# A change to a kernel

A Trainium2 kernel in raw Bass. Each change is traced through the code before it is run; then its result is given, and at the end why.

## The inputs

From the reference program:

~~~python
kernel_name = 'mk_perceiver_d2_seqx_r4_81c5ff'
~~~

The reference program's inputs, by name, type and shape:

~~~text
x: float32 [16, 64, 256]
ctx_1024: float32 [16, 1601, 256]
mask_BxS2_if0: int32 [16, 1601]
L0_xattn_Wk: float32 [256, 256]
L0_xattn_bk: float32 [256]
L0_xattn_Wv: float32 [256, 256]
L0_xattn_bv: float32 [256]
L0_xattn_Wq: float32 [256, 256]
L0_xattn_bq: float32 [256]
L0_xattn_Woff: float32 [80, 256]
L0_xattn_boff: float32 [80]
L0_xattn_Wo: float32 [256, 256]
L0_xattn_bo: float32 [256]
L0_attn_Wq: float32 [256, 256]
L0_attn_bq: float32 [256]
L0_attn_Wk: float32 [256, 256]
L0_attn_bk: float32 [256]
L0_attn_Wv: float32 [256, 256]
L0_attn_bv: float32 [256]
L0_attn_Wo: float32 [256, 256]
L0_attn_bo: float32 [256]
L0_attn_layerscale: float32 [256]
L0_ffn_router_scale: float32 [256]
L0_ffn_router_w: float32 [256, 8]
L0_ffn_gating_w: float32 [8, 2, 512, 256]
L0_ffn_linear_w: float32 [8, 512, 256]
L0_ffn_per_expert_scale: float32 [8]
L1_xattn_Wq: float32 [256, 1024]
L1_xattn_Wk: float32 [256, 1024]
L1_xattn_Wv: float32 [256, 1024]
L1_xattn_Wk_ip: float32 [256, 1024]
L1_xattn_Wv_ip: float32 [256, 1024]
L1_xattn_Wo: float32 [1024, 256]
L1_xattn_bo: float32 [256]
L1_attn_in_proj_w: float32 [512, 256]
L1_attn_conv_w: float32 [256, 4]
L1_attn_conv_b: float32 [256]
L1_attn_x_proj_w: float32 [33, 256]
L1_attn_A_log: float32 [256, 16]
L1_attn_D_param: float32 [256]
L1_attn_out_proj_w: float32 [256, 256]
L1_ffn_router_w: float32 [32, 256]
L1_ffn_router_bias: float32 [32]
L1_ffn_gate_w: float32 [32, 128, 256]
L1_ffn_up_w: float32 [32, 128, 256]
L1_ffn_down_w: float32 [32, 256, 128]
L1_ffn_sgate_w: float32 [512, 256]
L1_ffn_sup_w: float32 [512, 256]
L1_ffn_sdown_w: float32 [256, 512]
~~~

## The kernel

This version passes the check below. Parts that the changes do not touch are left out, as marked.

~~~python
import math
from contextlib import ExitStack
import concourse.bass as bass
from concourse import mybir
ALU = mybir.AluOpType
ACT = mybir.ActivationFunctionType
F32 = mybir.dt.float32
F32R = mybir.dt.float32r
I32 = mybir.dt.int32
AX = mybir.AxisListType.X
BANK = 512
P = 128
D = 256
C = D // P
NB, S = 16, 64
T = NB * S
NT = T // P
M = 1601
EPS = 1e-5
H0, HD0, NK = 16, 16, 5
PAIRS0 = H0 // 2
PK = PAIRS0 * NK
LOW, HIGH = 96, 1569
WN = LOW + M - HIGH
NWIN = 13
MPAD = NWIN * WN
# ... lines 27 to 37 left out
NS, KC = 16, 4
NPAR = 2 * NS + 1
E1, TOP1 = 32, 4
GROUPS = E1 // HC
SMALL = {}
# ... lines 43 to 45 left out
    ("boff", PK), ("bq", C), ("bk", C), ("rscale", C), ("pes", E0), ("rw0", C * E0),
    ("convw", C * KC), ("convb", C), ("alog", C * NS), ("dpar", C), ("rw1", C * E1), ("rb1", E1),
):
# ... lines 49 to 57 stand in the diff
    return ap.unsqueeze(dim).broadcast(dim, n)
def small(k, name):
    a, n = SMALL[name] if name in SMALL else EARLY[name]
    return (k.small if name in SMALL else k.early)[:, a:a + n]
# ... lines 62 to 68 left out
def norm_stage(nc, k, tag, clear=False, load=None):
    with ExitStack() as ctx:
        stats = ctx.enter_context(nc.sbuf_tensor(f"stats_{tag}", [P, NT, 6], F32))
        moments = ctx.enter_context(nc.sbuf_tensor(f"moments_{tag}", [P, NT, 2], F32))
        var_eps = ctx.enter_context(nc.sbuf_tensor(f"var_eps_{tag}", [P, NT], F32))
        rstd = ctx.enter_context(nc.sbuf_tensor(f"rstd_{tag}", [P, NT], F32))
        xn = ctx.enter_context(nc.sbuf_tensor(f"xn_{tag}", [P, NT, D], F32))
        turned = ctx.enter_context(nc.psum_tensor(f"turned_{tag}", [P, NT, BANK], F32))
        stats_done = ctx.enter_context(nc.semaphore(f"stats_done_{tag}"))
        moments_done = ctx.enter_context(nc.semaphore(f"moments_done_{tag}"))
        eps_added = ctx.enter_context(nc.semaphore(f"eps_added_{tag}"))
        rstd_done = ctx.enter_context(nc.semaphore(f"rstd_done_{tag}"))
        normed = ctx.enter_context(nc.semaphore(f"normed_{tag}"))
        tile_turned = ctx.enter_context(nc.semaphore(f"tile_turned_{tag}"))
        block = ctx.enter_context(nc.Block())
        if clear:
            @block.sync
            def _(sp):
                clear_semaphores(nc, sp)
        if load is not None:
            @block.sync
            def _(sp):
                load(sp)
# ... lines 92 to 105 left out
        def _(pool):
            pool.wait_ge(eps_added, 1)
            nc.gpsimd.tensor_tensor(rstd[:], var_eps[:], k.minus_half[:, 0:1].broadcast_to([P, NT]),
                                    ALU.pow).then_inc(rstd_done, 1)
        @block.tensor
        def _(pe):
            for t in range(NT):
                pe.wait_ge(normed, t + 1)
                for c in range(C):
                    last = nc.tensor.transpose(turned[:, t, c * P:(c + 1) * P], xn[:, t, c * P:(c + 1) * P], k.ident)
                last.then_inc(tile_turned, 1)
        @block.scalar
        def _(act):
            for t in range(NT):
                act.wait_ge(tile_turned, t + 1)
                nc.scalar.activation(k.h_t[:, :, t * P:(t + 1) * P],
                                     turned[:, t, 0:D].rearrange("p (c n) -> p c n", c=C), ACT.Copy)
def load_stage(nc, k, src):
    with ExitStack() as ctx:
# ... lines 125 to 136 left out
        block = ctx.enter_context(nc.Block())
        @block.sync
        def _(sp):
            sp.dma_start(mask_i[:], src["mask"]).then_inc(mask_in, 16)
            sp.dma_start(k.x[:], src["x"].rearrange("(t p) d -> p t d", p=P)).then_inc(rest_in, 16)
            sp.dma_start(k.small[:], src["small"]).then_inc(small_in, 16)
            sp.dma_start(k.rows[:], src["rows"]).then_inc(rest_in, 16)
            sp.dma_start(k.early[:], src["early"]).then_inc(rest_in, 16)
            sp.dma_start(k.bo1[:], src["bo1"]).then_inc(rest_in, 16)
            sp.wait_ge(rest_in, 64)
# ... lines 147 to 164 left out
        def _(pe):
            pe.wait_ge(len_step, 4)
            pe.wait_ge(consts_set, 1)
            nc.tensor.matmul(spread[:], k.ones[0:NB, :], diag[:], start=True, stop=True).then_inc(len_spread, 1)
def positions_stage(nc, k, src):
    with ExitStack() as ctx:
        def sb(name, shape, dt=F32):
            return ctx.enter_context(nc.sbuf_tensor(name, shape, dt))
        def sem(name):
            return ctx.enter_context(nc.semaphore(name))
# ... lines 175 to 188 left out
        side_done = sem("row_step")
        flag_summed = sem("flag_summed")
        block = ctx.enter_context(nc.Block())
# ... lines 192 to 197 stand in the diff
            for e in range(C):
                for g in range(2):
                    for c in range(C):
# ... lines 201 to 213 left out
            nc.tensor.matmul(flag_ps[:], far_any[:], k.ones[:, 0:1], start=True, stop=True).then_inc(flag_summed, 1)
        @block.scalar
        def _(act):
            for e in range(C):
                for g in range(2):
                    act.wait_ge(q_done, 2 * e + g + 1)
                    nc.scalar.activation(k.q0[:, e, g * 512:(g + 1) * 512], q_ps[:, e, g, :], ACT.Identity,
                                         bias=small(k, "bq")[:, e:e + 1]).then_inc(q_kept, 1)
        @block.vector
        def _(dve):
            def rep(ap):
                return ap.unsqueeze(1).broadcast_to([P, NB, PK])
# ... lines 226 to 273 left out
def near_attention(nc, k, src, ctx):
    def sb(name, shape, dt=F32):
        return ctx.enter_context(nc.sbuf_tensor(name, shape, dt))
    def ps(name, shape):
        return ctx.enter_context(nc.psum_tensor(name, shape, F32))
    def sem(name):
        return ctx.enter_context(nc.semaphore(name))
    wk, wv, w_in = k.wk0, k.wv0, k.wkv0_in
# ... lines 282 to 288 left out
    turned = sb("turned0", [P, 2, 512])
# ... lines 290 to 295 left out
    attn = sb("attn0", [P, PK])
    kept = sb("kept", [P, C, 2, S])
    kv_ps = ps("kv_ps", [P, 512])
    s_ps = ps("s_ps", [P, 2, 512])
    w_ps = ps("w_ps", [P, 2, 512])
    o_ps = ps("o_ps", [P, C, P])
    win_in = [sem(f"win_in{s}") for s in range(2)]
    kv_done, kv_kept, q_masked = sem("kv_done"), sem("kv_kept"), sem("q_masked")
    scored, dist_done, dist_abs, tent_done = sem("scored"), sem("dist_done"), sem("dist_abs"), sem("tent_done")
# ... lines 305 to 308 left out
    SOFT = 4
# ... lines 310 to 313 left out
    block = ctx.enter_context(nc.Block())
# ... lines 315 to 342 left out
            nc.tensor.matmul(kv_ps[:, C * WN:C * WN + D], k.ones[0:1, :], k.row("bv0"), start=False,
                             stop=True).then_inc(kv_done, 1)
# ... lines 345 to 502 left out
def far_attention(nc, k, src):
    with ExitStack() as ctx:
        def sb(name, shape, dt=F32):
            return ctx.enter_context(nc.sbuf_tensor(f"far_{name}", shape, dt))
        def ps(name, shape):
            return ctx.enter_context(nc.psum_tensor(f"far_{name}", shape, F32))
        def sem(name):
            return ctx.enter_context(nc.semaphore(f"far_{name}"))
        wk, wv, w_in = k.wk0, k.wv0, k.wkv0_in
# ... lines 512 to 516 left out
        turned = sb("turned", [P, 2, 512])
        part, score, shifted, weight, attn = (sb(n, [P, PK]) for n in ("part", "score", "shifted", "weight", "attn"))
        top, total, inv = (sb(n, [P, PAIRS0]) for n in ("top", "total", "inv"))
        kept, out_part, out_sum = sb("kept", [P, C, 2, S]), sb("out_part", [P, C, S]), sb("out_sum", [P, C, S])
        k_ps, v_ps, s_ps = ps("k_ps", [P, C, WN]), ps("v_ps", [P, D]), ps("s_ps", [P, 2, BANK])
        w_ps, o_ps = ps("w_ps", [P, 2, BANK]), ps("o_ps", [P, C, P])
        win_in, win2_in = sem("win_in"), sem("win2_in")
        k_done, k_kept, q_masked, scored = sem("k_done"), sem("k_kept"), sem("q_masked"), sem("scored")
# ... lines 525 to 527 left out
        attn_done, v_done, v_kept, dist2, dist2_abs, tent2_done = (
            sem(n) for n in ("attn_done", "v_done", "v_kept", "dist2", "dist2_abs", "tent2_done"))
        share_done, turned_done, turned_kept, out_done, masked, out_step, out_added, batch_out = (
            sem(n) for n in ("share_done", "turned_done", "turned_kept", "out_done", "masked", "out_step",
                             "out_added", "batch_out"))
        block = ctx.enter_context(nc.Block())
# ... lines 534 to 573 left out
                    nc.tensor.matmul(v_ps[:], k.ones[0:1, :], k.row("bv0"), start=False, stop=True).then_inc(v_done, 1)
# ... lines 575 to 639 left out
        def _(dve):
# ... lines 641 to 648 left out
            with dve.Fori(0, NB) as b:
                def scores(j, n):
# ... lines 651 to 662 left out
                def outputs(j, n):
# ... lines 664 to 669 left out
                    nc.vector.tensor_tensor(
                        kept[:], o_ps[:].rearrange("p c (r q) -> p c r q", r=2),
                        small(k, "mask2").unsqueeze(1).unsqueeze(3).broadcast_to([P, C, 2, S]),
                        ALU.mult).then_inc(masked, 1)
                    dve.wait_ge(masked, n + 2)
                    nc.vector.tensor_tensor(out_part[:], kept[:, :, 0, :], kept[:, :, 1, :],
                                            ALU.add).then_inc(out_step, 1)
                    dve.wait_ge(out_step, n + 1)
                    dve.wait_ge(out_added, n + (b + 1))
                    nc.vector.tensor_tensor(out_sum[:], out_sum[:], out_part[:], ALU.add).then_inc(out_added, 1)
                windows(dve, b, scores)
                at = b * 5
                dve.wait_ge(score_done, b * (NWIN + 1) + (NWIN + 1))
                nc.vector.tensor_reduce(top[:], paired(score), AX, ALU.max).then_inc(soft, 1)
                dve.wait_ge(soft, at + 1)
                nc.vector.tensor_tensor(paired(shifted), paired(score), by_pair(top), ALU.subtract).then_inc(shift, 1)
# ... lines 686 to 688 left out
                nc.vector.tensor_reduce(total[:], paired(weight), AX, ALU.add).then_inc(soft, 1)
                dve.wait_ge(soft, at + 2)
                nc.vector.reciprocal(inv[:], total[:]).then_inc(soft, 1)
                dve.wait_ge(soft, at + 3)
# ... lines 693 to 696 left out
                nc.vector.tensor_copy(k.ctx_t[:, :, bass.ds(b * S, S)], out_sum[:]).then_inc(soft, 1)
                dve.wait_ge(soft, at + 5)
                nc.vector.memset(out_sum[:], 0.0).then_inc(out_added, 1)
def local_attention(nc, k, src):
    far = nc.values_load(k.far_count[0:1, 0:1], min_val=0, max_val=1 << 23)
    with nc.If(far < 1):
        with ExitStack() as ctx:
# ... lines 704 to 733 stand in the diff
        block = ctx.enter_context(nc.Block())
        @block.sync
        def _(sp):
            sp.dma_start(out.rearrange("(t p) d -> p t d", p=P), k.x[:]).then_inc(stored, 16)
            sp.wait_ge(stored, 16)
def self_attention(nc, k, src):
# ... lines 740 to 881 stand in the diff
    with ExitStack() as ctx:
        def sb(name, shape, dt=F32):
            return ctx.enter_context(nc.sbuf_tensor(f"{name}_r{layer}", shape, dt))
        def sem(name):
            return ctx.enter_context(nc.semaphore(f"{name}_r{layer}"))
# ... lines 887 to 896 left out
        squared, w_scaled, logits_done = sem("squared"), sem("w_scaled"), sem("logits_done")
        rms_in, rms_done, step, shift_done, exp_done = (sem(x) for x in ("rms_in", "rms_done", "step", "shift", "exp"))
        padded, maxed, cut, marked_done = sem("padded"), sem("maxed"), sem("cut"), sem("marked")
        block = ctx.enter_context(nc.Block())
        @block.scalar
        def _(act):
            if layer == 0:
                nc.scalar.activation(square[:], k.h_t[:], ACT.Square).then_inc(squared, 1)
            experts_w.first_hi(act, k.h_t)
            act.wait_ge(shift_done, 1)
            nc.scalar.activation(weight[:], shifted[:], ACT.Exp).then_inc(exp_done, 1)
        @block.gpsimd
        def _(pool):
            experts_w.first_lo(pool)
            if layer == 0:
                pool.wait_ge(rms_in, 1)
                nc.gpsimd.tensor_tensor(rms[:], mean_sq[:], k.minus_half[:, 0:1].broadcast_to([P, NT]),
                                        ALU.pow).then_inc(rms_done, 1)
# ... lines 915 to 998 left out
        def sb(name, shape, dt=F32):
            return scope.enter_context(nc.sbuf_tensor(f"{name}_w{layer}", shape, dt))
        def sem(name):
            return scope.enter_context(nc.semaphore(f"{name}_w{layer}"))
# ... lines 1003 to 1008 left out
        self.h_t = [sb(f"h_{part}", [P, C, T], F32R) for part in ("hi", "lo")]
# ... lines 1010 to 1064 left out
        def sb(name, shape, dt=F32):
            return ctx.enter_context(nc.sbuf_tensor(f"{name}_e{layer}", shape, dt))
        def parts(name, shape):
            return [sb(f"{name}_hi", shape, F32R), sb(f"{name}_lo", shape, F32R)]
        def bank(name, n):
            return [ctx.enter_context(nc.psum_tensor(f"{name}{j}_e{layer}", [P, BANK], F32)) for j in range(n)]
        def sem(name):
            return ctx.enter_context(nc.semaphore(f"{name}_e{layer}"))
# ... lines 1073 to 1075 left out
        g_ps, u_ps, y_ps = bank("g_ps", 2), bank("u_ps", 2), bank("y_ps", 4)
        up_done, gate_done, y_done = sem("up_done"), sem("gate_done"), sem("y_done")
        gated = sem("gated")
        hidden_hi = sem("hidden_hi")
        hidden_split = sem("hidden_split")
        x_added = sem("x_added")
        first_added = sem("first_added")
        block = ctx.enter_context(nc.Block())
# ... lines 1084 to 1088 left out
        def _(sp):
            with sp.Fori(1, GROUPS_ALL) as g:
                sp.wait_ge(w.up_split, g * C)
                w.load(sp, g)
            if then is not None:
                then.load_first(sp)
# ... lines 1095 to 1228 left out
        self.i, self.each, self.split_each, self.at, self.splits = i, uses_per_tile // 2, splits_per_tile, at, splits
    def place(self, back=0):
        at = self.at - back
# ... lines 1232 to 1240 left out
    half = (M + 1) // 2
# ... lines 1242 to 1259 left out
        def sb(name, shape, dt=F32):
            return scope.enter_context(nc.sbuf_tensor(name, shape, dt))
        self.nc, self.src = nc, src
# ... lines 1263 to 1280 left out
def cross_attention(nc, k, src, first):
# ... lines 1282 to 1284 left out
    SCALE = HD1 ** -0.5
    TXT_EVEN = TXT + TXT % 2
    with ExitStack() as ctx:
        def sb(name, shape, dt=F32):
            return ctx.enter_context(nc.sbuf_tensor(name, shape, dt))
        def ps(name, shape):
            return ctx.enter_context(nc.psum_tensor(name, shape, F32))
        def sem(name):
            return ctx.enter_context(nc.semaphore(name))
        staged, wk, wq = first.staged, first.wk, first.wq
        wo = first.w_shared[:].rearrange("p (h d) -> p h d", h=PAIRS1)
# ... lines 1296 to 1303 left out
        bias = [sb(f"bias1{s}", [P, 2]) for s in range(2)]
# ... lines 1305 to 1307 left out
        ot = sb("ot1", [P, 4, P])
        head_out = sb("head_out", [P, PAIRS1, P])
        s_ps = ps("s1_ps", [P, 4, BANK])
        t_ps = [ps(f"t1_ps{j}", [P, BANK]) for j in range(2)]
        txt_ps, img_ps = ps("txt_ps", [P, BANK]), ps("img_ps", [P, BANK])
        wq_in, wk_in, wv_in, wo_in = first.wq_in, first.wk_in, sem("wv1_in"), sem("wo1_in")
        queried, projected = sem("queried"), sem("projected")
        piece_in, hi_done, ct_split, cn_split = first.piece_in, first.hi_done, first.ct_split, sem("cn_split")
        scored, topped, bias_done, exp_done = sem("scored1"), sem("topped1"), sem("bias1_done"), sem("exp1_done")
# ... lines 1317 to 1322 left out
        block = ctx.enter_context(nc.Block())
# ... lines 1324 to 1426 left out
            def turn(ring, g):
                bank = use(ring, True)
                for j in range(1 if g == 0 else 4):
                    blk = 0 if g == 0 else 4 * (g - 1) + j
                    first, width = (0, TXT) if g == 0 else (TXT + blk * IBLK, IBLK)
                    last = nc.tensor.transpose(t_ps[bank][0:width, j * P:(j + 1) * P],
                                               prob[:, first:first + width], k.ident)
                last.then_inc(t_done[bank], 1)
# ... lines 1435 to 1526 left out
        def keep(eng, copy, ring, out, rows=P, cols=BANK):
# ... lines 1528 to 1530 left out
        def keep_hi(act, ring, out, rows=P, cols=BANK):
# ... lines 1532 to 1534 left out
        def keep_lo(dve, ring, out, hi, rows=P, cols=BANK):
# ... lines 1536 to 1647 left out
def scan_layer(nc, k, src):
    HALF = T // 2
    HB = NB // 2
    with ExitStack() as outer:
        def keep(name, shape, dt=F32):
# ... lines 1653 to 1661 left out
        gated = keep("gated_y", [P, C, T])
        w_out_in = outer.enter_context(nc.semaphore("w_out_in"))
        with ExitStack() as ctx:
# ... lines 1665 to 1667 left out
            ps = ctx.enter_context(nc.psum_tensor("xz_ps", [P, 2 * C, 2, BANK], F32))
            proj_in = ctx.enter_context(nc.semaphore("proj_in"))
            projected = ctx.enter_context(nc.semaphore("projected"))
# ... lines 1671 to 1675 left out
            def _(sp):
                sp.dma_start(w_in_proj[:], src["win"]).then_inc(proj_in, 16)
                sp.dma_start(w_out[:], src["wout"]).then_inc(w_out_in, 16)
# ... lines 1679 to 1721 left out
        with ExitStack() as ctx:
# ... lines 1723 to 1733 left out
            exp_done = ctx.enter_context(nc.semaphore("exp_a_done"))
# ... lines 1735 to 1737 left out
            def _(sp):
                sp.dma_start(w_par[:], src["wpar"]).then_inc(par_in, 16)
# ... lines 1740 to 1784 left out
            def sb(name, shape):
                return ctx.enter_context(nc.sbuf_tensor(name, shape, F32))
            def sem(name):
                return ctx.enter_context(nc.semaphore(name))
# ... lines 1789 to 1901 left out
        with ExitStack() as ctx:
            o_ps = ctx.enter_context(nc.psum_tensor("scan_o_ps", [P, NT, BANK], F32))
            o_done = ctx.enter_context(nc.semaphore("scan_o_done"))
            block = ctx.enter_context(nc.Block())
            @block.tensor
            def _(pe):
                pe.wait_ge(w_out_in, 16)
                for t in range(NT):
                    for c in range(C):
                        last = nc.tensor.matmul(o_ps[:, t, 0:D], gated[:, c, t * P:(t + 1) * P], w_out[:, c, :],
                                                start=c == 0, stop=c == C - 1)
                    last.then_inc(o_done, 1)
            @block.vector
            def _(dve):
                for t in range(NT):
                    dve.wait_ge(o_done, t + 1)
                    nc.vector.tensor_tensor(k.x[:, t, :], k.x[:, t, :], o_ps[:, t, 0:D], ALU.add)
def perceiver_program(nc, src, out):
    with ExitStack() as ctx:
        k = Chip()
        def sb(name, shape, dt=F32, scope=ctx):
            return scope.enter_context(nc.sbuf_tensor(name, shape, dt))
        k.x = sb("x_sb", [P, NT, D])
        k.h_t = sb("h_t", [P, C, T])
        k.small = sb("small", [P, SMALL_N])
        k.ident = small(k, "ident")
        k.ones = sb("ones", [P, P])
        k.minus_half = sb("minus_half", [P, 1])
        k.log_s = sb("log_s", [P, 1])
        k.length = sb("length", [P, NB])
        k.far_count = sb("far_count", [1, 1], I32)
        k.combine = sb("combine", [P, NT, E1])
        k.bo1 = sb("bo1", [1, D])
        with ExitStack() as attentions:
# ... lines 1936 to 1941 stand in the diff
                k.pos = sb("pos", [P, NB + 1, PK], scope=local)
                k.ctx_t = sb("ctx_out_t", [P, C, T], scope=local)
                k.wq0, k.woff0 = sb("wq0", [P, C, D], scope=local), sb("woff0", [P, C, 2, PK], scope=local)
                k.wk0, k.wv0 = sb("wk0", [P, C, D], scope=local), sb("wv0", [P, C, D], scope=local)
                k.wq0_in, k.woff0_in, k.wkv0_in, k.iota_in = (
                    local.enter_context(nc.semaphore(n)) for n in ("wq0_in", "woff0_in", "wkv0_in", "iota_in"))
# ... lines 1948 to 1962 stand in the diff
                w = ExpertWeights(nc, ffn, 0, src["up0"], src["down0"])
                norm_stage(nc, k, "c", load=lambda sp: w.load(sp, 0))
# ... lines 1965 to 1975 left out
def _small_arrays(np, a):
    part = np.arange(P)
    near = np.concatenate([np.arange(LOW), np.arange(HIGH, M)])
    loc = (part % S)[:, None]
    ref = np.tile(np.arange(NK) + (-NK // 2), PAIRS0)
    def rep(v):
        return np.broadcast_to(np.asarray(v).reshape(1, -1), (P, np.asarray(v).size))
# ... lines 1983 to 1986 left out
    parts = dict(
        ident=np.eye(P), mask8=(part[:, None] // HD0 == np.arange(8)[None]) * 0.125,
        mask2=((part[:, None] % 32) // HD0 == np.arange(2)[None]), ref=rep(ref), loc=loc,
        boff=np.repeat(boff, S, axis=0), bq=cols(a["L0_xattn_bq"]), bk=cols(a["L0_xattn_bk"]),
        rscale=cols(a["L0_ffn_router_scale"]), pes=rep(a["L0_ffn_per_expert_scale"]),
        rw0=cols(a["L0_ffn_router_w"]), convw=cols(a["L1_attn_conv_w"]), convb=cols(a["L1_attn_conv_b"]),
# ... lines 1993 to 2001 stand in the diff
def _laid_out(np, a):
    def chunks(w):
        w = np.asarray(w)
        return w.reshape(w.shape[0] // P, P, -1).transpose(1, 0, 2)
    ctx = np.asarray(a["ctx_1024"])
    ctx_t = np.zeros((NB, P, C, MPAD), ctx.dtype)
# ... lines 2008 to 2018 left out
    sdown = np.asarray(a["L1_ffn_sdown_w"]).T.reshape(1, HC, P, D).transpose(0, 2, 1, 3)
    rows = np.arange(NWIN * WN)
    packed = _small_arrays(np, a)
# ... lines 2022 to 2035 stand in the diff
        wk1=np.stack([chunks(np.asarray(a[n]).T) for n in ("L1_xattn_Wk", "L1_xattn_Wk_ip")], axis=1),
        wv1=np.stack([chunks(a[n]) for n in ("L1_xattn_Wv", "L1_xattn_Wv_ip")], axis=1),
# ... lines 2038 to 2043 left out
def kernel(**inputs):
# ... lines 2045 to 2049 left out
    arrays = {f"in_{n}": v for n, v in laid.items()}
# ... lines 2051 to 2056 left out
~~~

## The check

Each version is built for the chip and then run in the instruction-level simulator with its race detector on. The run must end, and the outputs must be finite and agree with the reference within bounds. A version can fail by a data race, a semaphore race, a deadlock, NaN or inf, wrong values, a read of memory that it has not written, or a refusal by the build. The simulator fills memory that was never written with NaN and refuses most reads of bytes that still belong to an earlier tile.

## Change 1, to the kernel above

~~~diff
--- before.py
+++ after.py
@@ -49,9 +49,12 @@
     SMALL[_name] = (_at, _n)
     _at += _n
 SMALL_N = _at
-EARLY = {"same": (0, P), "iota": (P, WN), "ls": (P + WN, D)}
-EARLY_N = P + WN + D
-ROWS = {n: i for i, n in enumerate(("bv0", "bo0", "bqa", "bka", "bva", "boa"))}
+EARLY = {"iota": (0, WN)}
+EARLY_N = WN
+ROWS = {n: i for i, n in enumerate(("bv0",))}
+BIASES = {"same": (0, P), "bo0": (P, D), "ls": (P + D, D), "boa": (P + 2 * D, D), "bva": (P + 3 * D, D),
+          "bqka": (P + 4 * D, 2 * D)}
+BIASES_N = P + 6 * D
 class Chip:
     pass
 def broadcast(ap, dim, n):
@@ -192,6 +195,10 @@
         @block.sync
         def _(sp):
             sp.wait_ge(k.iota_in, 16)
+        @block.gpsimd
+        def _(pool):
+            pool.wait_ge(k.biases_in, 16)
+            nc.gpsimd.tensor_tensor(k.x[:], k.x[:], k.bias("bo0").unsqueeze(1).broadcast_to([P, NT, D]), ALU.add)
         @block.tensor
         def _(pe):
             pe.wait_ge(wq_in, 16)
@@ -704,30 +711,6 @@
             near_attention(nc, k, src, ctx)
     with nc.Else():
         far_attention(nc, k, src)
-def after_local(nc, k, src):
-    with ExitStack() as ctx:
-        wo = ctx.enter_context(nc.sbuf_tensor("wo0", [P, C, D], F32))
-        y_ps = ctx.enter_context(nc.psum_tensor("y0_ps", [P, NT, BANK], F32))
-        wo_in = ctx.enter_context(nc.semaphore("wo0_in"))
-        y_done = ctx.enter_context(nc.semaphore("y0_done"))
-        block = ctx.enter_context(nc.Block())
-        @block.sync
-        def _(sp):
-            sp.dma_start(wo[:], src["wo0"]).then_inc(wo_in, 16)
-        @block.tensor
-        def _(pe):
-            pe.wait_ge(wo_in, 16)
-            for t in range(NT):
-                for c in range(C):
-                    nc.tensor.matmul(y_ps[:, t, 0:D], k.ctx_t[:, c, t * P:(t + 1) * P], wo[:, c, :],
-                                     start=c == 0, stop=False)
-                nc.tensor.matmul(y_ps[:, t, 0:D], k.ones[0:1, :], k.row("bo0"), start=False,
-                                 stop=True).then_inc(y_done, 1)
-        @block.vector
-        def _(dve):
-            for t in range(NT):
-                dve.wait_ge(y_done, t + 1)
-                nc.vector.tensor_tensor(k.x[:, t, :], k.x[:, t, :], y_ps[:, t, 0:D], ALU.add)
 def store_stage(nc, k, out):
     with ExitStack() as ctx:
         stored = ctx.enter_context(nc.semaphore("stored"))
@@ -740,142 +723,244 @@
     with ExitStack() as ctx:
         def sb(name, shape, dt=F32):
             return ctx.enter_context(nc.sbuf_tensor(name, shape, dt))
+        def pair(name, shape):
+            return [sb(f"{name}{s}", shape) for s in range(2)]
         def bank(name):
-            return [ctx.enter_context(nc.psum_tensor(f"{name}{s}", [P, BANK], F32)) for s in range(2)]
+            return ctx.enter_context(nc.psum_tensor(name, [P, BANK], F32))
         def sem(name):
             return ctx.enter_context(nc.semaphore(name))
-        w = {n: sb(f"{n}a_w", [P, C, D]) for n in ("q", "k", "v", "o")}
-        h = [sb(f"ha{s}", [P, C, P]) for s in range(2)]
-        stats = [sb(f"stats_qk{s}", [P, 2, 6]) for s in range(2)]
-        moments = [sb(f"moments_qk{s}", [P, 2, 2]) for s in range(2)]
-        var_eps = [sb(f"var_eps_qk{s}", [P, 2]) for s in range(2)]
-        rstd = [sb(f"rstd_qk{s}", [P, 2]) for s in range(2)]
-        qkn = [sb(f"qkn{s}", [P, 2, D]) for s in range(2)]
-        qkt = [sb(f"qkt{s}", [P, 2, C, P]) for s in range(2)]
-        v = [sb(f"va{s}", [P, D]) for s in range(2)]
-        attn = [sb(f"attn_a{s}", [P, P]) for s in range(2)]
-        own = [sb(f"own{s}", [P, P]) for s in range(2)]
-        ot = [sb(f"ot_a{s}", [P, C, P]) for s in range(2)]
-        scaled = [sb(f"scaled{s}", [P, D]) for s in range(2)]
-        spare = sb("spare", [P, 1])
-        qk_ps, vy_ps, t_ps, s_ps = bank("qk_ps"), bank("vy_ps"), bank("t_ps"), bank("sa_ps")
-        w_in = sem("wa_in")
-        h_copied, qk_done, v_done = sem("h_copied"), sem("qk_done"), sem("va_done")
-        stat, aggr, eps_added, rstd_done, normed = (sem(f"{n}_qk") for n in ("stat", "aggr", "eps", "rstd", "normed"))
-        v_kept, qk_turned, qk_kept, scored = sem("va_kept"), sem("qk_turned"), sem("qk_kept"), sem("a_scored")
-        gated, masked, o_done, o_kept = sem("a_gated"), sem("a_masked"), sem("a_o_done"), sem("a_o_kept")
-        y_done, y_scaled, x_added = sem("a_y_done"), sem("a_y_scaled"), sem("a_x_added")
+        w = k.wa
+        stats, moments = sb("stats_b", [P, NT, 6]), sb("moments_b", [P, NT, 2])
+        var_eps, rstd = sb("var_eps_b", [P, NT]), sb("rstd_b", [P, NT])
+        xn = pair("xn_b", [P, D])
+        wo_scaled, bo_scaled = sb("wo_scaled", [P, C, D]), sb("bo_scaled", [P, D])
+        qk = pair("qk_a", [P, 2, D])
+        stats_qk, moments_qk = pair("stats_qk", [P, 2, 6]), pair("moments_qk", [P, 2, 2])
+        var_qk, rstd_qk = pair("var_qk", [P, 2]), pair("rstd_qk", [P, 2])
+        qkn = pair("qkn", [P, 2, D])
+        qkt = pair("qkt", [P, 2, C, P])
+        v = pair("va", [P, D])
+        attn, own = pair("attn_a", [P, P]), pair("own", [P, P])
+        ot = pair("ot_a", [P, C, P])
+        y0_ps, turn_ps, v_ps, qkt_ps, s_ps, oy_ps = (
+            bank(n) for n in ("y0_ps", "turn_ps", "va_ps", "qkt_ps", "sa_ps", "oy_ps"))
+        qk_ps = [bank(f"qk_ps{s}") for s in range(2)]
+        w_scaled, bo_added = sem("wo_scaled_done"), sem("bo_scaled_added")
+        y0_done, x0_added, stat, aggr, eps_added, rstd_done = (
+            sem(f"{n}_b") for n in ("y0_done", "x0_added", "stat", "aggr", "eps", "rstd_done"))
+        normed, turned, h_kept = sem("normed_b"), sem("turned_b"), sem("h_kept_b")
+        qk_done, v_done, qk_biased, v_kept = (sem(n) for n in ("qk_done", "va_done", "qk_biased", "va_kept"))
+        stat_qk, aggr_qk, eps_qk, rstd_qk_done, normed_qk = (
+            sem(f"{n}_qk") for n in ("stat", "aggr", "eps", "rstd_done", "normed"))
+        qk_turned, qk_kept, scored, gated, masked = (
+            sem(n) for n in ("qk_turned", "qk_kept", "a_scored", "a_gated", "a_masked"))
+        o_done, o_kept, y_done, x_added = (sem(n) for n in ("a_o_done", "a_o_kept", "a_y_done", "a_x_added"))
         block = ctx.enter_context(nc.Block())
-        @block.sync
-        def _(sp):
-            for n, a in (("q", src["wqa"]), ("k", src["wka"]), ("v", src["wva"]), ("o", src["woa"])):
-                sp.dma_start(w[n][:], a).then_inc(w_in, 16)
+        def half(t):
+            return slice((t % 2) * D, (t % 2 + 1) * D)
+        def quarter(t):
+            return slice((t % 2) * P, (t % 2 + 1) * P)
+        @block.tensor
+        def _(pe):
+            def first_output(t):
+                if t >= 2:
+                    pe.wait_ge(x0_added, t - 1)
+                for c in range(C):
+                    last = nc.tensor.matmul(y0_ps[:, half(t)], k.ctx_t[:, c, t * P:(t + 1) * P], w["o0"][:, c, :],
+                                            start=c == 0, stop=c == C - 1)
+                last.then_inc(y0_done, 1)
+            def turn(t):
+                pe.wait_ge(normed, t + 1)
+                if t >= 2:
+                    pe.wait_ge(h_kept, t - 1)
+                for c in range(C):
+                    at = (t % 2) * D + c * P
+                    last = nc.tensor.transpose(turn_ps[:, at:at + P], xn[t % 2][:, c * P:(c + 1) * P], k.ident)
+                last.then_inc(turned, 1)
+            def queries_keys(t):
+                pe.wait_ge(h_kept, t + 1)
+                if t >= 2:
+                    pe.wait_ge(qk_biased, t - 1)
+                for c in range(C):
+                    last = nc.tensor.matmul(qk_ps[t % 2][:], k.h_t[:, c, t * P:(t + 1) * P], w["qk"][:, c, :],
+                                            start=c == 0, stop=c == C - 1)
+                last.then_inc(qk_done, 1)
+            def values(t):
+                if t >= 2:
+                    pe.wait_ge(v_kept, t - 1)
+                for c in range(C):
+                    last = nc.tensor.matmul(v_ps[:, half(t)], k.h_t[:, c, t * P:(t + 1) * P], w["v"][:, c, :],
+                                            start=c == 0, stop=c == C - 1)
+                last.then_inc(v_done, 1)
+            def turn_queries_keys(t):
+                pe.wait_ge(normed_qk, t + 1)
+                if t >= 1:
+                    pe.wait_ge(qk_kept, t)
+                for j in range(2):
+                    for c in range(C):
+                        last = nc.tensor.transpose(qkt_ps[:, (j * C + c) * P:(j * C + c + 1) * P],
+                                                   qkn[t % 2][:, j, c * P:(c + 1) * P], k.ident)
+                last.then_inc(qk_turned, 1)
+            def scores(t):
+                pe.wait_ge(qk_kept, t + 1)
+                if t >= 2:
+                    pe.wait_ge(gated, t - 1)
+                for c in range(C):
+                    last = nc.tensor.matmul(s_ps[:, quarter(t)], qkt[t % 2][:, 1, c, :], qkt[t % 2][:, 0, c, :],
+                                            start=c == 0, stop=c == C - 1)
+                last.then_inc(scored, 1)
+            def outputs(t):
+                pe.wait_ge(masked, t + 1)
+                pe.wait_ge(v_kept, t + 1)
+                if t >= 1:
+                    pe.wait_ge(o_kept, t)
+                for c in range(C):
+                    last = nc.tensor.matmul(oy_ps[:, c * P:(c + 1) * P], v[t % 2][:, c * P:(c + 1) * P], own[t % 2][:],
+                                            start=True, stop=True)
+                last.then_inc(o_done, 1)
+            def projected(t):
+                pe.wait_ge(o_kept, t + 1)
+                if t >= 1:
+                    pe.wait_ge(x_added, t)
+                for c in range(C):
+                    last = nc.tensor.matmul(oy_ps[:, D:2 * D], ot[t % 2][:, c, :], wo_scaled[:, c, :],
+                                            start=c == 0, stop=c == C - 1)
+                last.then_inc(y_done, 1)
+            pe.wait_ge(k.wo0_in, 16)
+            first_output(0)
+            first_output(1)
+            pe.wait_ge(k.wa_in, 16 * 3)
+            pe.wait_ge(w_scaled, 1)
+            for t in range(NT + 1):
+                if t < NT:
+                    turn(t)
+                if t:
+                    turn_queries_keys(t - 1)
+                if t < NT:
+                    queries_keys(t)
+                if t:
+                    scores(t - 1)
+                if t < NT:
+                    values(t)
+                if t:
+                    outputs(t - 1)
+                if t + 2 < NT:
+                    first_output(t + 2)
+                if t:
+                    projected(t - 1)
+        @block.scalar
+        def _(act):
+            for t in range(NT + 1):
+                if t < NT:
+                    act.wait_ge(turned, t + 1)
+                    nc.scalar.activation(k.h_t[:, :, t * P:(t + 1) * P],
+                                         turn_ps[:, half(t)].rearrange("p (c n) -> p c n", c=C),
+                                         ACT.Copy).then_inc(h_kept, 1)
+                if t:
+                    s, u = (t - 1) % 2, t - 1
+                    act.wait_ge(qk_turned, u + 1)
+                    nc.scalar.activation(qkt[s][:].rearrange("p j c n -> p (j c n)"), qkt_ps[:],
+                                         ACT.Copy).then_inc(qk_kept, 1)
+                    act.wait_ge(scored, u + 1)
+                    nc.scalar.activation(attn[s][:], s_ps[:, quarter(u)], ACT.Sigmoid, bias=k.log_s[:, 0:1],
+                                         scale=1.0 / math.sqrt(D)).then_inc(gated, 1)
+                    act.wait_ge(o_done, u + 1)
+                    nc.scalar.activation(ot[s][:].rearrange("p c n -> p (c n)"), oy_ps[:, 0:D],
+                                         ACT.Copy).then_inc(o_kept, 1)
         @block.gpsimd
         def _(pool):
-            with pool.Fori(0, NT // 2) as i:
-                for s in range(2):
-                    pool.wait_ge(x_added, i * 2 + 2)
-                    nc.gpsimd.tensor_copy(h[s][:], k.h_t[:, :, bass.ds(i * 2 * P + s * P, P)]).then_inc(h_copied, 1)
-                for s in range(2):
-                    pool.wait_ge(eps_added, i * 2 + (s + 1))
-                    nc.gpsimd.tensor_tensor(rstd[s][:], var_eps[s][:], k.minus_half[:, 0:1].broadcast_to([P, 2]),
-                                            ALU.pow).then_inc(rstd_done, 1)
-        @block.tensor
-        def _(pe):
-            pe.wait_ge(w_in, 64)
-            with pe.Fori(0, NT // 2) as i:
-                for s in range(2):
-                    pe.wait_ge(h_copied, i * 2 + (s + 1))
-                    for j, n in enumerate("qk"):
-                        for c in range(C):
-                            nc.tensor.matmul(qk_ps[s][:, j * D:(j + 1) * D], h[s][:, c, :], w[n][:, c, :],
-                                             start=c == 0, stop=False)
-                        last = nc.tensor.matmul(qk_ps[s][:, j * D:(j + 1) * D], k.ones[0:1, :], k.row(f"b{n}a"),
-                                                start=False, stop=True)
-                    last.then_inc(qk_done, 1)
-                    for c in range(C):
-                        nc.tensor.matmul(vy_ps[s][:, 0:D], h[s][:, c, :], w["v"][:, c, :], start=c == 0, stop=False)
-                    nc.tensor.matmul(vy_ps[s][:, 0:D], k.ones[0:1, :], k.row("bva"), start=False,
-                                     stop=True).then_inc(v_done, 1)
-                for s in range(2):
-                    pe.wait_ge(normed, i * 2 + (s + 1))
-                    for j in range(2):
-                        for c in range(C):
-                            last = nc.tensor.transpose(t_ps[s][:, (j * C + c) * P:(j * C + c + 1) * P],
-                                                       qkn[s][:, j, c * P:(c + 1) * P], k.ident)
-                    last.then_inc(qk_turned, 1)
-                for s in range(2):
-                    pe.wait_ge(qk_kept, i * 2 + (s + 1))
-                    for c in range(C):
-                        last = nc.tensor.matmul(s_ps[s][:, 0:P], qkt[s][:, 1, c, :], qkt[s][:, 0, c, :],
-                                                start=c == 0, stop=c == C - 1)
-                    last.then_inc(scored, 1)
-                for s in range(2):
-                    pe.wait_ge(masked, i * 2 + (s + 1))
-                    pe.wait_ge(v_kept, i * 2 + (s + 1))
-                    for c in range(C):
-                        last = nc.tensor.matmul(t_ps[s][:, c * P:(c + 1) * P], v[s][:, c * P:(c + 1) * P], own[s][:],
-                                                start=True, stop=True)
-                    last.then_inc(o_done, 1)
-                for s in range(2):
-                    pe.wait_ge(o_kept, i * 2 + (s + 1))
-                    for c in range(C):
-                        nc.tensor.matmul(vy_ps[s][:, 0:D], ot[s][:, c, :], w["o"][:, c, :], start=c == 0, stop=False)
-                    nc.tensor.matmul(vy_ps[s][:, 0:D], k.ones[0:1, :], k.row("boa"), start=False,
-                                     stop=True).then_inc(y_done, 1)
-        @block.scalar
-        def _(act):
-            with act.Fori(0, NT // 2) as i:
-                for s in range(2):
-                    act.wait_ge(v_done, i * 2 + (s + 1))
-                    nc.scalar.activation(v[s][:], vy_ps[s][:, 0:D], ACT.Copy).then_inc(v_kept, 1)
-                for s in range(2):
-                    act.wait_ge(qk_turned, i * 2 + (s + 1))
-                    nc.scalar.activation(qkt[s][:].rearrange("p j c n -> p (j c n)"), t_ps[s][:],
-                                         ACT.Copy).then_inc(qk_kept, 1)
-                for s in range(2):
-                    act.wait_ge(scored, i * 2 + (s + 1))
-                    nc.scalar.activation(attn[s][:], s_ps[s][:, 0:P], ACT.Sigmoid, bias=k.log_s[:, 0:1],
-                                         scale=1.0 / math.sqrt(D)).then_inc(gated, 1)
-                for s in range(2):
-                    act.wait_ge(o_done, i * 2 + (s + 1))
-                    nc.scalar.activation(ot[s][:].rearrange("p c n -> p (c n)"), t_ps[s][:, 0:D],
-                                         ACT.Copy).then_inc(o_kept, 1)
+            ls = k.bias("ls")
+            def root_of_norm(t):
+                pool.wait_ge(eps_added, t + 1)
+                nc.gpsimd.tensor_tensor(rstd[:, t:t + 1], var_eps[:, t:t + 1], k.minus_half[:, 0:1],
+                                        ALU.pow).then_inc(rstd_done, 1)
+            def root_of_queries_keys(t):
+                pool.wait_ge(eps_qk, t + 1)
+                nc.gpsimd.tensor_tensor(rstd_qk[t % 2][:], var_qk[t % 2][:], k.minus_half[:, 0:1].broadcast_to([P, 2]),
+                                        ALU.pow).then_inc(rstd_qk_done, 1)
+            pool.wait_ge(k.wa_in, 16 * 3)
+            nc.gpsimd.tensor_tensor(wo_scaled[:], w["o"][:], ls.unsqueeze(1).broadcast_to([P, C, D]),
+                                    ALU.mult).then_inc(w_scaled, 1)
+            root_of_norm(0)
+            nc.gpsimd.tensor_tensor(bo_scaled[:], k.bias("boa"), ls, ALU.mult).then_inc(w_scaled, 1)
+            root_of_norm(1)
+            pool.wait_ge(w_scaled, 2)
+            for t in range(NT):
+                pool.wait_ge(normed, t + 1)
+                nc.gpsimd.tensor_tensor(k.x[:, t, :], k.x[:, t, :], bo_scaled[:], ALU.add).then_inc(bo_added, 1)
+                root_of_queries_keys(t)
+                if t + 2 < NT:
+                    root_of_norm(t + 2)
         @block.vector
         def _(dve):
-            dve.sem_inc(x_added, 2)
-            with dve.Fori(0, NT // 2) as i:
-                for s in range(2):
-                    dve.wait_ge(qk_done, i * 2 + (s + 1))
-                    for j in range(2):
-                        nc.vector.bn_stats(stats[s][:, j, :], qk_ps[s][:, j * D:(j + 1) * D]).then_inc(stat, 1)
-                dve.wait_ge(stat, i * 4 + 4)
-                nc.vector.memset(spare[:], 0.0)
-                for s in range(2):
-                    for j in range(2):
-                        nc.vector.bn_aggr(moments[s][:, j, :], stats[s][:, j, :]).then_inc(aggr, 1)
-                for s in range(2):
-                    dve.wait_ge(aggr, i * 4 + (2 * s + 2))
-                    nc.vector.tensor_scalar(var_eps[s][:], moments[s][:, :, 1], EPS, None,
-                                            ALU.add).then_inc(eps_added, 1)
-                for s in range(2):
-                    dve.wait_ge(rstd_done, i * 2 + (s + 1))
-                    for j in range(2):
-                        last = nc.vector.tensor_scalar(qkn[s][:, j, :], qk_ps[s][:, j * D:(j + 1) * D],
-                                                       moments[s][:, j, 0:1], rstd[s][:, j:j + 1],
-                                                       ALU.subtract, ALU.mult)
-                    last.then_inc(normed, 1)
-                for s in range(2):
-                    dve.wait_ge(gated, i * 2 + (s + 1))
-                    nc.vector.tensor_tensor(own[s][:], attn[s][:], small(k, "same"), ALU.mult).then_inc(masked, 1)
-                for s in range(2):
-                    dve.wait_ge(y_done, i * 2 + (s + 1))
-                    nc.vector.tensor_tensor(scaled[s][:], vy_ps[s][:, 0:D], small(k, "ls"),
-                                            ALU.mult).then_inc(y_scaled, 1)
-                for s in range(2):
-                    dve.wait_ge(y_scaled, i * 2 + (s + 1))
-                    xt = k.x[:, bass.ds(i * 2 + s, 1), :].rearrange("p a d -> p (a d)")
-                    nc.vector.tensor_tensor(xt, xt, scaled[s][:], ALU.add).then_inc(x_added, 1)
+            def add_first_output(t):
+                dve.wait_ge(y0_done, t + 1)
+                nc.vector.tensor_tensor(k.x[:, t, :], k.x[:, t, :], y0_ps[:, half(t)], ALU.add).then_inc(x0_added, 1)
+                dve.wait_ge(x0_added, t + 1)
+                nc.vector.bn_stats(stats[:, t, :], k.x[:, t, :]).then_inc(stat, 1)
+                dve.wait_ge(stat, t + 1)
+                nc.vector.bn_aggr(moments[:, t, :], stats[:, t, :]).then_inc(aggr, 1)
+                dve.wait_ge(aggr, t + 1)
+                nc.vector.tensor_scalar(var_eps[:, t:t + 1], moments[:, t, 1:2], EPS, None,
+                                        ALU.add).then_inc(eps_added, 1)
+            def norm(t):
+                dve.wait_ge(rstd_done, t + 1)
+                if t >= 2:
+                    dve.wait_ge(turned, t - 1)
+                nc.vector.tensor_scalar(xn[t % 2][:], k.x[:, t, :], moments[:, t, 0:1], rstd[:, t:t + 1],
+                                        ALU.subtract, ALU.mult).then_inc(normed, 1)
+            def bias_queries_keys(t):
+                dve.wait_ge(qk_done, t + 1)
+                nc.vector.tensor_tensor(qk[t % 2][:].rearrange("p j d -> p (j d)"), qk_ps[t % 2][:], k.bias("bqka"),
+                                        ALU.add).then_inc(qk_biased, 1)
+            def measure_queries_keys(t):
+                s = t % 2
+                dve.wait_ge(qk_biased, t + 1)
+                for j in range(2):
+                    nc.vector.bn_stats(stats_qk[s][:, j, :], qk[s][:, j, :]).then_inc(stat_qk, 1)
+                for j in range(2):
+                    dve.wait_ge(stat_qk, 2 * t + j + 1)
+                    nc.vector.bn_aggr(moments_qk[s][:, j, :], stats_qk[s][:, j, :]).then_inc(aggr_qk, 1)
+                dve.wait_ge(aggr_qk, 2 * t + 2)
+                nc.vector.tensor_scalar(var_qk[s][:], moments_qk[s][:, :, 1], EPS, None, ALU.add).then_inc(eps_qk, 1)
+            def norm_queries_keys(t):
+                s = t % 2
+                dve.wait_ge(rstd_qk_done, t + 1)
+                if t >= 2:
+                    dve.wait_ge(qk_turned, t - 1)
+                for j in range(2):
+                    last = nc.vector.tensor_scalar(qkn[s][:, j, :], qk[s][:, j, :], moments_qk[s][:, j, 0:1],
+                                                   rstd_qk[s][:, j:j + 1], ALU.subtract, ALU.mult)
+                last.then_inc(normed_qk, 1)
+            def mask_other_batch(t):
+                dve.wait_ge(gated, t + 1)
+                nc.vector.tensor_tensor(own[t % 2][:], attn[t % 2][:], k.bias("same"), ALU.mult).then_inc(masked, 1)
+            def bias_values(t):
+                dve.wait_ge(v_done, t + 1)
+                nc.vector.tensor_tensor(v[t % 2][:], v_ps[:, half(t)], k.bias("bva"), ALU.add).then_inc(v_kept, 1)
+            def add_projected(t):
+                dve.wait_ge(y_done, t + 1)
+                dve.wait_ge(bo_added, t + 1)
+                nc.vector.tensor_tensor(k.x[:, t, :], k.x[:, t, :], oy_ps[:, D:2 * D], ALU.add).then_inc(x_added, 1)
+            add_first_output(0)
+            add_first_output(1)
+            norm(0)
+            for t in range(NT + 1):
+                if t:
+                    norm_queries_keys(t - 1)
+                if t < NT:
+                    bias_queries_keys(t)
+                if t:
+                    mask_other_batch(t - 1)
+                if t < NT:
+                    measure_queries_keys(t)
+                    bias_values(t)
+                if t + 2 < NT:
+                    add_first_output(t + 2)
+                if t + 1 < NT:
+                    norm(t + 1)
+                if t:
+                    add_projected(t - 1)
 def route(nc, k, layer, experts_w):
     n, top_n = (E0, 2) if layer == 0 else (E1, TOP1)
     PAD, MARK = -1e30, 1e30
@@ -1936,6 +2021,12 @@
             rows = k.rows = sb("rows", [1, len(ROWS), D], scope=attentions)
             k.early = sb("early", [P, EARLY_N], scope=attentions)
             k.row = lambda name: rows[:, ROWS[name], :]
+            biases = sb("biases", [P, BIASES_N], scope=attentions)
+            k.bias = lambda name: biases[:, BIASES[name][0]:BIASES[name][0] + BIASES[name][1]]
+            k.wa = {n: sb(f"{n}_w", [P, C, m], scope=attentions)
+                    for n, m in (("o0", D), ("qk", 2 * D), ("v", D), ("o", D))}
+            k.biases_in, k.wo0_in, k.wa_in = (
+                attentions.enter_context(nc.semaphore(n)) for n in ("biases_in", "wo0_in", "wa_in"))
             with ExitStack() as local:
                 k.iota_all = sb("iota_all", [P, NWIN * WN], scope=local)
                 k.q0 = sb("q0", [P, C, T], scope=local)
@@ -1948,15 +2039,16 @@
                 def load_local(sp):
                     for buffer, name, loaded in ((k.wq0, "wq0", k.wq0_in), (k.woff0, "woff0", k.woff0_in),
                                                  (k.wk0, "wk0", k.wkv0_in), (k.wv0, "wv0", k.wkv0_in),
-                                                 (k.iota_all, "iota_all", k.iota_in)):
+                                                 (k.iota_all, "iota_all", k.iota_in), (biases, "biases", k.biases_in),
+                                                 (k.wa["o0"], "wo0", k.wo0_in), (k.wa["qk"], "wqka", k.wa_in),
+                                                 (k.wa["v"], "wva", k.wa_in), (k.wa["o"], "woa", k.wa_in),
+                                                 ):
                         sp.dma_start(buffer[:], src[name]).then_inc(loaded, 16)
                 load_stage(nc, k, src)
                 norm_stage(nc, k, "a", load=load_local)
                 positions_stage(nc, k, src)
                 local_attention(nc, k, src)
-                after_local(nc, k, src)
-            norm_stage(nc, k, "b")
-            self_attention(nc, k, src)
+                self_attention(nc, k, src)
         with ExitStack() as cross:
             first = CrossFirst(nc, cross, src)
             with ExitStack() as ffn:
@@ -1993,9 +2085,12 @@
         alog=cols(a["L1_attn_A_log"]), dpar=cols(a["L1_attn_D_param"]),
         rw1=cols(np.asarray(a["L1_ffn_router_w"]).T), rb1=rep(a["L1_ffn_router_bias"]),
     )
-    early = dict(same=(part[:, None] // S == part[None] // S), iota=rep(near), ls=rep(a["L0_attn_layerscale"]))
+    early = dict(iota=rep(near))
+    biases = dict(same=(part[:, None] // S == part[None] // S), bo0=rep(a["L0_xattn_bo"]), ls=rep(a["L0_attn_layerscale"]),
+                  boa=rep(a["L0_attn_bo"]), bva=rep(a["L0_attn_bv"]),
+                  bqka=np.concatenate([rep(a["L0_attn_bq"]), rep(a["L0_attn_bk"])], axis=1))
     packed = []
-    for arrays, places in ((parts, SMALL), (early, EARLY)):
+    for arrays, places in ((parts, SMALL), (early, EARLY), (biases, BIASES)):
         assert list(arrays) == list(places) and all(v.shape == (P, places[n][1]) for n, v in arrays.items())
         packed.append(np.concatenate([np.asarray(v, dtype=np.float32) for v in arrays.values()], axis=1))
     return packed
@@ -2022,14 +2117,13 @@
     laid = dict(
         iota_all=np.broadcast_to(np.where(rows < M, rows, 1 << 20).astype(np.float32), (P, NWIN * WN)),
         x=np.asarray(a["x"]).reshape(T, D), mask=a["mask_BxS2_if0"], small=packed[0], early=packed[1],
-        rows=np.stack([np.asarray(a[n]) for n in ("L0_xattn_bv", "L0_xattn_bo", "L0_attn_bq", "L0_attn_bk",
-                                                  "L0_attn_bv", "L0_attn_bo")])[None],
+        biases=packed[2], rows=np.asarray(a["L0_xattn_bv"])[None, None],
         bo1=np.asarray(a["L1_xattn_bo"])[None],
         ctx_t=ctx_t, ctx_n=ctx_n.transpose(0, 2, 1, 3),
         wq0=chunks(np.asarray(a["L0_xattn_Wq"]).T), wk0=chunks(np.asarray(a["L0_xattn_Wk"]).T),
         wv0=chunks(np.asarray(a["L0_xattn_Wv"]).T), wo0=chunks(np.asarray(a["L0_xattn_Wo"]).T),
         woff0=chunks(woff.T).reshape(P, C, 2, PK),
-        wqa=chunks(np.asarray(a["L0_attn_Wq"]).T), wka=chunks(np.asarray(a["L0_attn_Wk"]).T),
+        wqka=np.concatenate([chunks(np.asarray(a[n]).T) for n in ("L0_attn_Wq", "L0_attn_Wk")], axis=2),
         wva=chunks(np.asarray(a["L0_attn_Wv"]).T), woa=chunks(np.asarray(a["L0_attn_Wo"]).T),
         up0=up0.transpose(0, 3, 2, 1), down0=np.asarray(a["L0_ffn_linear_w"]).reshape(E0, HC, P, D).transpose(0, 2, 1, 3),
         wq1=chunks(a["L1_xattn_Wq"]),
~~~

### Trace

1. The diff, hunk by hunk.
 - Constants: `EARLY` keeps only `iota`, `ROWS` keeps only `bv0`, and new `BIASES` holds P + 6D = 1664 columns.
 - `positions_stage`: a Pool add of `bo0` into `k.x`, behind `biases_in`.
 - `after_local` is removed (`wo0`, `y0_ps` with one bank per tile, `wo0_in`, `y0_done`).
 - `self_attention` is rewritten: fused first output, norm b, attention. It uses single banks `y0_ps`, `turn_ps`, `va_ps`, `qkt_ps`, `sa_ps`, `oy_ps` and two `qk_ps`, with about thirty semaphores.
 - `perceiver_program`: `biases`, `k.wa`, three semaphores and five more DMAs in `load_local`. `self_attention` moves inside `local`, and norm b goes.
 - Host arrays: `biases`, `wqka`, a smaller `rows`.

2. Do host layout and offsets agree? The dict order is same, bo0, ls, boa, bva, bqka, the same as `BIASES`. Widths are 128, 256, 256, 256, 256, 512, so the starts are 0, 128, 384, 640, 896, 1152 and the end is 1664. `wqka` joins two (128, 2, 256) arrays on axis 2 into (128, 2, 512), matching `w["qk"]` with m = 2D. `rows` is (1, 1, 256), matching `len(ROWS)` = 1. These agree.

3. Are the new operands loaded before use? `pool.wait_ge(k.biases_in, 16)` covers one DMA. `k.wo0_in` reaches 16 from one DMA. `k.wa_in` takes three DMAs, and both PE and Pool wait for 48, the full sum, so the DMA page's partial-count warning does not bite. DVE reads `k.bias(...)` in a later block than the Pool wait. `ctx_t` is still in scope, since `self_attention` stands in `local`.

4. Arithmetic. x gets bo0 on Pool, then `y0_ps`, before `bn_stats`. The projection uses `wo_scaled` = Wo·ls, and `bo_scaled` = bo·ls is added separately: (o·Wo + bo)·ls is kept. The q and k biases are added before their statistics, and the v bias before the outputs. Score and output matmuls keep the old operand roles. The values are right if ordering holds.

5. Operand rules and space. Pool touches only SBUF. Each DVE `tensor_tensor` has at most one PSUM input. `qk_ps` output is 512 fp32, one bank. Banks total 6 + 2 = 8, which fits. SBUF grows by 6656 + 10240 bytes for biases and weights, less 5120 + 1536 for `rows` and `early`, so about 10 KiB in the local scope. The attention window buffers are left out, so the total cannot be formed.

6. Is there a deadlock? First trips: PE issues `first_output(0)` and `(1)`. DVE runs `add_first_output(0)`, `(1)`. Pool gives `w_scaled` 1, then `rstd_done` 1 and 2. DVE `norm(0)` gives `normed` 1, PE `turn(0)`, ACT `h_kept` 1, PE `queries_keys(0)` and `values(0)`. `first_output(2)` needs `x0_added` 1. DVE `norm_queries_keys(0)` needs `rstd_qk_done` 1, given by Pool after `normed` 1 and `eps_qk` 1. At t = 1 PE `outputs(0)` needs `masked` 1 and `v_kept` 1, both reachable before DVE blocks on `y0_done` 4. Middle, t = 4: `norm(5)` needs `rstd_done` 6, made by Pool at its t = 3 after `eps_qk` 4, already given. Last, t = 8: PE `projected(7)` waits `o_kept` 8 and `x_added` 7, and DVE ends on `y_done` 8, `bo_added` 8. No cycle appears.

7. SBUF slots. `xn[t % 2]` waits `turned` t-1. `qkn` waits `qk_turned` t-1. `own[s]` at t follows `gated` t+1, which follows `scores(t)`, issued on PE after `outputs(t-2)`. `v[s]` follows `v_done` t+1, also after `outputs(t-2)`. `rstd_qk[s]` is rewritten after `eps_qk` t+1, behind DVE's read at t-2. In `k.x`, Pool adds after `normed` t+1 and DVE adds after `bo_added` t+1. All ordered.

8. PSUM by bank. The PSUM page says any two engines in one bank × quadrant collide even at disjoint columns, so the halves need order between them, not only reuse of the same half.
 - `turn_ps`: `turn(t+1)` is issued after `queries_keys(t)`, which waited `h_kept` t+1. Closed.
 - `va_ps`: `values(t+1)` follows `h_kept` t+2, hence `norm(t+1)`, which DVE runs after `bias_values(t)`. Closed.
 - `sa_ps`: `scores(t+1)` follows `outputs(t)`, which waited `masked` t+1, behind `gated` t+1. Closed.
 - `oy_ps`: `projected(t)` waits `o_kept` t+1. `outputs(t)` waits `masked` t+1, which DVE gives after `add_projected(t-1)`. Closed.
 - `qkt_ps` waits `qk_kept` t. `qk_ps` has its own bank for each parity.

9. `y0_ps` in the loop: `first_output(2)` writes half 0. Can DVE still be reading half 1? PE has passed `h_kept` 1, which needs `norm(0)`, after `add_first_output(1)`. Ordered. `first_output(3)` likewise sits behind `norm(1)`, after `add_first_output(2)`.

10. `y0_ps` at the start: PE issues
 `first_output(0)`
 `first_output(1)`
 and `if t >= 2: pe.wait_ge(x0_added, t - 1)` is skipped for both. After tile 0, `y0_done` is 1. DVE, with no earlier work, passes `dve.wait_ge(y0_done, t + 1)` and reads `y0_ps[:, 0:256]` on 128 partitions. PE at the same time writes `y0_ps[:, 256:512]` in the same 2 KiB bank and all four quadrants. The next wait on PE is `k.wa_in`, after both. Nothing orders the DVE read with the second pair of matmuls, and both become ready at once. The removed `after_local` gave each tile its own bank in `[P, NT, BANK]`, so it never had this overlap. Bytes are disjoint, but the bank is shared.

11. Weighing. Values, counts, slots and waits hold. The one open place is the `y0_ps` bank between `first_output(1)` and `add_first_output(0)`, met on every ordinary schedule. The forecast is a PSUM bank conflict reported as a race. The remaining doubts are whether the detector takes whole banks or only bytes, and the unformed SBUF total.

Verdict before the run: it fails with a data race (chance of passing: 36 in 100).

### Result

The version failed with a data race.

~~~text
PsumBankConflict: PSUM bank conflict (core 0): DVE READ(y0_ps) and the earlier PE WRITE(y0_ps) both use PSUM bank 0, partitions 0-31, and nothing orders them: the earlier instruction is PE instruction #1102 and engine DVE is only synchronized with PE instructions through #1100.
Prior Instruction I-2058 :  PE Matmult out=[dt.float32@y0_ps_set+256:[[512, 128], [1, 256]]] in=[dt.float32@o0_w_set+256:[[512, 128], [1, 256]], dt.float32@ctx_out_t_set+1152:[[2048, 128], [1, 128]]] start_tensor_calc=False stop_tensor_calc=True tile_size=(128, 128) tile_position=(0, 0)  update:S[y0_done_b]++1
Current Instruction I-2431 : DVE TensorTensor wait:S[y0_done_b]>=1 out=[dt.float32@x_sb_set:[[2048, 128], [1, 256]]] in=[dt.float32@x_sb_set:[[2048, 128], [1, 256]], dt.float32@y0_ps_set:[[512, 128], [1, 256]]] op=AluOpType.add  update:S[x0_added_b]++1
~~~

## Trying a fix

Step 10 found this: I-2058 is the second matmul of `first_output(1)`, writing `y0_ps` from column 256. I-2431 is `add_first_output(0)`, released by `y0_done_b` >= 1, so DVE knows PE only through #1100, not #1102. That first read must wait for both opening outputs.

~~~diff
--- before.py
+++ after.py
@@ -895,5 +895,5 @@
         def _(dve):
             def add_first_output(t):
-                dve.wait_ge(y0_done, t + 1)
+                dve.wait_ge(y0_done, max(t + 1, 2))
                 nc.vector.tensor_tensor(k.x[:, t, :], k.x[:, t, :], y0_ps[:, half(t)], ALU.add).then_inc(x0_added, 1)
                 dve.wait_ge(x0_added, t + 1)
~~~

Tile 0 now waits for count 2, which PE reaches before it needs anything from DVE, so no cycle arises. Later writes of `y0_ps` follow `h_kept`, hence `norm(t)`, hence the read of tile t + 1. The other shared banks are ordered by the chains in step 8. No space or count is added. What remains is a later fault that this stop hid, such as a value or ordering error in the rewritten attention. Chance of passing: 86 in 100.

The patched version passed the check.

The pass confirms that counting both opening outputs before the first read orders the `y0_ps` bank. It also bears out the traced orders of the other shared banks in the simulator; the patched version was not run on a chip. This cures the fault and gives up only the overlap of tile 0's read with tile 1's matmuls. A PE wait for `x0_added` 1 before `first_output(1)` is another place to mend.

## Why change 1 failed

The deciding rule, in the message and on the Trainium skill's PSUM page, is that two engines may not use one bank and quadrant unordered, even where their bytes are disjoint. Before the change, `[P, NT, BANK]` gave each tile its own bank.

A run on a chip can go wrong too: the page reports `PSUM_COLLISION`, status 1004 and wrong read data for a TensorE write beside a VectorE read, even at disjoint columns, when they overlap in time.

The trace in hindsight. The forecast was right, and step 10 decided it. Recounted: 1664 columns, 6 + 2 = 8 banks, 6656 + 10240 - 5120 - 1536 = 10240 bytes, and the bank orders of steps 8 and 9 hold. The result settles step 11's doubts: the detector takes whole banks, and the version was built, so SBUF space sufficed. The failing run stopped before it could test the other shared banks; the patched version keeps their layout and waits, and it passed.

To carry over. When tiles that had a PSUM bank each are packed into column halves of one bank, another engine's access to one half must be ordered against the matmuls that write the other half in the same quadrants. A reuse wait on the same half need not give that order, so check every trip, the opening trips that skip the wait included.
